# A change to a kernel

A Trainium2 kernel in raw Bass. Each change is traced through the code before it is run; then its result is given, and at the end why.

## The inputs

From the reference program:

~~~python
kernel_name = 'mk_perceiver_d2_seqx_r4_5978d6'
~~~

The reference program's inputs, by name, type and shape:

~~~text
x: float32 [2, 256, 256]
ctx_1024: float32 [2, 4096, 256]
fside_1x1xSxS2_0: float32 [1, 1, 256, 4096]
L0_xattn_Wq: float32 [256, 512]
L0_xattn_Wk: float32 [256, 512]
L0_xattn_Wv: float32 [256, 512]
L0_xattn_Wo: float32 [512, 256]
L0_xattn_bo: float32 [256]
L0_attn_Wq: float32 [256, 256]
L0_attn_Wk: float32 [256, 256]
L0_attn_Wv: float32 [256, 256]
L0_attn_Wb: float32 [256, 4]
L0_attn_Wgamma: float32 [256, 4]
L0_attn_rot_logit: float32 [4]
L0_attn_conv_q: float32 [256, 4]
L0_attn_conv_k: float32 [256, 4]
L0_attn_conv_v: float32 [256, 4]
L0_attn_o_norm_w: float32 [64]
L0_attn_Wo: float32 [256, 256]
L0_attn_frac_conv_w: float32 [4, 256, 2]
L0_attn_frac_gate_w: float32 [256, 1]
L0_attn_frac_gate_b: float32 [1]
L0_attn_mixer_norm_w: float32 [256]
L0_ffn_router_W: float32 [256, 15]
L0_ffn_router_b: float32 [15]
L0_ffn_sW1: float32 [256, 256]
L0_ffn_sb1: float32 [256]
L0_ffn_sW2: float32 [256, 256]
L0_ffn_sb2: float32 [256]
L0_ffn_eW1: float32 [15, 256, 256]
L0_ffn_eb1: float32 [15, 256]
L0_ffn_eW2: float32 [15, 256, 256]
L0_ffn_eb2: float32 [15, 256]
L1_xattn_Wq: float32 [1024, 256]
L1_xattn_Wk: float32 [1024, 256]
L1_xattn_Wv: float32 [1024, 256]
L1_xattn_Wp: float32 [256, 1024]
L1_attn_wq: float32 [256, 256]
L1_attn_bq: float32 [256]
L1_attn_wk: float32 [256, 256]
L1_attn_bk: float32 [256]
L1_attn_wv: float32 [256, 256]
L1_attn_bv: float32 [256]
L1_attn_wo: float32 [256, 256]
L1_attn_bo: float32 [256]
L1_ffn_wf: float32 [256, 256]
L1_ffn_uf: float32 [256, 256]
L1_ffn_bf: float32 [256]
L1_ffn_wi: float32 [256, 256]
L1_ffn_ui: float32 [256, 256]
L1_ffn_bi: float32 [256]
L1_ffn_wc: float32 [256, 256]
L1_ffn_uc: float32 [256, 256]
L1_ffn_bc: float32 [256]
L1_ffn_wo: float32 [256, 256]
L1_ffn_uo: float32 [256, 256]
L1_ffn_bo: float32 [256]
L1_ffn_in_c: float32 [256]
~~~

## The kernel

This version passes the check below. Parts that the changes do not touch are left out, as marked.

~~~python
from contextlib import ExitStack
import numpy as np
import concourse.bass as bass
from concourse import mybir
F32 = mybir.dt.float32
F32R = mybir.dt.float32r
I32 = mybir.dt.int32
ALU = mybir.AluOpType
ACT = mybir.ActivationFunctionType
AX = mybir.AxisListType
P = 128
FREE = 1
B, S, D, S2 = 2, 256, 256, 4096
T = B * S // P
DC = D // P
LN_EPS = 1e-5
class Core:
    def __init__(self, nc, stack):
        self.nc, self.stack = nc, stack
        self.ps = stack.enter_context(nc.psum_tensor("ps", [P, 8, 512], F32))
        self.X = self.sb("X", [P, T, D])
        self.XN = self.sb("XN", [P, T, D])
        self.XNT = self.sb("XNT", [P, DC, T * P])
        self.ident = self.sb("ident", [P, P])
        self.ones = self.sb("ones", [P, P])
# ... lines 26 to 41 left out
        self.ln_turned, self.ln_ready = self.sem("ln_turned"), self.sem("ln_ready")
# ... lines 43 to 46 left out
def start(nc, c, a):
    cleared = c.sem("ident_cleared")
    with nc.Block() as block:
        @block.sync
        def _(sync):
            load_weights(c, sync, a["wqkv0"], 0)
            load_context(c, sync, a["ctx_t"], 0, range(1))
            sync.dma_start(c.X[:, :, :], a["x"].rearrange("b (u p) d -> p (b u) d", p=P)).then_inc(c.x_in, 16)
# ... lines 55 to 59 left out
        def _(dve):
# ... lines 61 to 63 left out
        def _(pool):
            pool.memset(c.ident[:, :], 0.0).then_inc(cleared, 1)
# ... lines 66 to 83 left out
def norm_vector_moments(c, dve, k):
    if k == 0:
        dve.wait_ge(c.x_in, 16)
    for t in range(T):
        dve.bn_stats(c.stats[:, t, :], c.X[:, t, :]).then_inc(c.ln_part, 1)
# ... lines 89 to 91 left out
def norm_scalar(c, act, k):
    act.wait_ge(c.ln_var, T * (k + 1))
    act.activation(c.deviation[:, :], c.moments[:, :, 1], ACT.Sqrt, bias=c.eps[:, 0:1]).then_inc(c.ln_std, 1)
def norm_vector_rows(c, dve, k):
# ... lines 96 to 98 left out
    for t in range(T):
        dve.tensor_scalar(c.XN[:, t, :], c.X[:, t, :], c.moments[:, t, 0:1], c.inverse[:, t:t + 1],
                          ALU.subtract, ALU.mult).then_inc(c.ln_rows, 1)
def norm_vector_turned(c, dve, k, bank=0):
    dve.wait_ge(c.ln_turned, k + 1)
    dve.tensor_copy(c.XNT[:, :, :], c.ps[:, bank:bank + DC, :]).then_inc(c.ln_ready, 1)
# ... lines 105 to 110 left out
def keep_streaming(c, pe, n, bank=7):
    for _ in range(n):
        pe.matmul(c.ps[:, bank, :], c.WI[:, 0, 0, 0:P], c.WI[:, 0, :, :].rearrange("p j n -> p (j n)"),
                  start=True, stop=True)
# ... lines 115 to 125 left out
def load_bias(c, queue, bias):
    queue.dma_start(c.BIAS[:, :, :], bias.rearrange("(u p) n -> p u n", p=P)).then_inc(c.bias_in, 16)
# ... lines 128 to 131 left out
def cross_attention(nc, c, k, tag, wqkv, w_out, b_out, ctx_t, biased, heads, scale):
    PAIRS, HD = heads // 2, 64
    START = c.iterations
# ... lines 135 to 142 left out
    NP = 2 * NG
    HQ = 4
# ... lines 145 to 147 left out
    with ExitStack() as stack:
# ... lines 149 to 158 left out
        E = sb("scores", [P, NP, HQ, 2, P])
# ... lines 160 to 221 left out
        with nc.Block() as block:
            @block.sync
            def _(sync):
# ... lines 225 to 254 left out
            def _(pool):
                def sums(m, kps=NP):
                    for kp in range(1, kps):
# ... lines 258 to 260 left out
                        pool.tensor_tensor(both(SUM[:, :, :, :]), both((E[:, 0] if kp == 1 else SUM)[:, :, :, :]),
                                           both(E[:, kp, :, :, :]), ALU.add).then_inc(summed, 1)
# ... lines 263 to 274 left out
            def _(pe):
# ... lines 276 to 322 left out
                def scores(p, kp):
                    first = isinstance(p, int) and p == START
# ... lines 325 to 463 left out
                if biased:
# ... lines 465 to 477 left out
                    pe.wait_ge(c.ln_ready, k + 1)
# ... lines 479 to 483 left out
                else:
# ... lines 485 to 488 left out
                    pe.matmul(c.ps[:, 2, 0:D], c.ones[0:1, 0:P], bo[0:1, :], start=True, stop=True).then_inc(b_done, 1)
                    pe.wait_ge(c.ln_ready, k + 1)
# ... lines 491 to 502 left out
            def _(act):
                def keys_out(count, g, bank):
                    act.wait_ge(piece_done, count)
                    act.activation(KT[:, g * KG:(g + 1) * KG], c.ps[:, bank, :], ACT.Copy).then_inc(piece_kept, 1)
                def piece_out(m, which):
# ... lines 508 to 513 left out
                    else:
                        act.wait_ge(piece_done, count)
                        act.activation(VS[:, 4 * g:4 * g + 4, :].rearrange("p a n -> p (a n)"),
                                       c.ps[:, piece_bank(m, which), :], ACT.Copy).then_inc(piece_kept, 1)
                def queries_out(p):
                    act.wait_ge(q_done, p + 1)
                    act.activation(QS[:, :], c.ps[:, QUERIES, 0:S], ACT.Copy, scale=scale).then_inc(q_kept, 1)
                def scores_out(p, kp, attending):
# ... lines 522 to 524 left out
                    act.activation(both(E[:, kp, :, :, :]), scores_bank(kp), ACT.Copy).then_inc(scores_kept, 1)
                def output(m):
                    act.wait_ge(weighed, m + 1)
                    act.activation(OT[:, :], c.ps[:, OUT, :], ACT.Copy).then_inc(o_kept, 1)
                def output_last(m):
                    act.wait_ge(weighed, m + 1)
                    act.wait_ge(projected, 2 * m)
                    for h in range(2):
                        half = slice(h * S, (h + 1) * S)
                        act.activation(OT[:, half], c.ps[:, OUT, half], ACT.Copy).then_inc(
                            o_kept if h else first_kept, 1)
                def exponential(p, kp):
                    act.wait_ge(lowered, NP * p + kp + 1)
                    at = both(E[:, kp, :, :, :])
                    act.activation(at, at, ACT.Exp).then_inc(exp_done, 1)
# ... lines 540 to 568 left out
                def bias_out(kp):
                    act.wait_ge(bias_turned, kp + 1)
                    act.activation(bias_view(kp), turn_view(kp), ACT.Copy).then_inc(bias_kept, 1)
# ... lines 572 to 595 left out
            def _(dve):
# ... lines 597 to 624 left out
                def find_peaks(p):
                    dve.wait_ge(peaks_turned, p + 1)
                    dve.tensor_reduce(c.ps[:, PEAKS, 0:HQ], c.ps[:, TURNED_PEAKS, :].rearrange("p (a j) -> p a j", a=HQ),
                                      AX.X, ALU.max, negate=True).then_inc(peaks_found, 1)
# ... lines 629 to 633 left out
                def sum_late(m):
                    for j in range(2):
                        kp = LATE_SUMS + 2 * j
                        dve.wait_ge(exp_done, NP * m + kp + 2)
                        dve.tensor_tensor(LATE[j].rearrange("p n a j -> p a n j"), E[:, kp, :, :, :],
                                          E[:, kp + 1, :, :, :], ALU.add).then_inc(late_summed, 1)
# ... lines 640 to 687 left out
                if b_out is not None:
                    dve.wait_ge(b_done, 1)
                    for t in range(T):
                        dve.tensor_tensor(c.X[:, t, :], c.X[:, t, :], c.ps[:, 2, 0:D], ALU.add).then_inc(b_added, 1)
# ... lines 692 to 738 left out
def delta_rule(nc, c, k, a):
    H, HD, M = 4, 64, T * 4
    NCH = S // CH
    with ExitStack() as stack:
# ... lines 743 to 749 left out
        CW = sb("conv_w", [P, 3, DC, 4])
# ... lines 751 to 778 left out
        X = sb("inv", [P, M, P])
        XT = sb("inv_t", [P, M, P])
        PR = sb("product", [P, M, P])
# ... lines 782 to 788 left out
        FRS = sb("frac_squares", [P, T, 2])
# ... lines 790 to 846 left out
        with nc.Block() as block:
            @block.sync
            def _(sync):
# ... lines 850 to 864 left out
            def _(pe):
# ... lines 866 to 882 left out
                pe.wait_ge(c.ln_ready, k + 1)
# ... lines 884 to 1006 left out
                def attend(first, b):
                    pe.wait_ge(ut_done, B * (3 + 4 * first - 1) + b + 1)
# ... lines 1009 to 1057 left out
            def _(act):
# ... lines 1059 to 1062 left out
                for s in range(1, 3):
                    act.wait_ge(lin_done, s + 1)
                    for j in range(DC):
                        act.activation(Y[:, s, j, :], c.ps[:, 2 + 2 * s + j, :], ACT.Copy,
                                       scale=CW[:, s, j, 3:4]).then_inc(first_tap, 1)
# ... lines 1068 to 1070 left out
                act.activation(G9[:, :, 8], c.ps[:, 0, 0:T * 16].rearrange("p (t n) -> p t n", n=16)[:, :, 8],
                               ACT.Sigmoid, bias=GB[:, 0:1]).then_inc(gates_done, 1)
# ... lines 1073 to 1077 left out
                for m in range(M):
                    act.activation(U[:, m, :], bank2(6)[:, m * HD:(m + 1) * HD], ACT.Copy,
                                   scale=G9[:, m // H, m % H:m % H + 1]).then_inc(v_ready, 1)
                def next_keys_out(g):
                    act.wait_ge(piece_done, KEYS_BEFORE + g + 1)
                    act.activation(c.KT[:, g * KG:(g + 1) * KG], c.ps[:, key_bank(g), :], ACT.Copy).then_inc(piece_kept, 1)
                for t in range(T):
                    next_keys_out(t)
                    act.wait_ge(norm_sums, 1)
                    for m in range(t * H, (t + 1) * H):
                        act.activation(X[:, m, 0:HD], Q[:, m, :], ACT.Square, accum_out=NQ[:, 0, m:m + 1]).then_inc(act_step, 1)
                for s in range(2):
# ... lines 1090 to 1093 left out
                    act.activation(NS[:, s, :], NQ[:, s, :], ACT.Sqrt, bias=NEPS[:, 0:1]).then_inc(norm_roots, 1)
                for g in range(4, 6):
                    next_keys_out(g)
                for s in range(1, 3):
                    act.wait_ge(turned, s)
                    act.activation(CT[:, s - 1, :, :], c.ps[:, 2 + 2 * s:4 + 2 * s, :], ACT.Copy).then_inc(turned_kept, 1)
                act.wait_ge(turned, 3)
                act.activation(WQ[:, :, :, :, CH:3 * CH].rearrange("p u t x c -> p (u t x) c"),
                               c.ps[:, 0:2, :].rearrange("p a (y c) -> p (a y) c", c=2 * CH),
                               ACT.Copy).then_inc(turned_kept, 1)
# ... lines 1104 to 1106 left out
                for t in range(T):
                    act.activation(FR[:, t, :], bank2(0)[:, t * D:(t + 1) * D], ACT.Square,
                                   accum_out=FRS[:, t, 0:1]).then_inc(act_step, 1)
                act.wait_ge(act_step, M + T)
                act.activation(FRS[:, :, 1], FRS[:, :, 0], ACT.Sqrt, scale=1.0 / D, bias=c.eps[:, 0:1]).then_inc(norm_roots, 1)
                act.wait_ge(uw_done, 1)
                act.activation(U[:, 0:M // B, :].rearrange("p m d -> p (m d)"), c.ps[:, 2, :],
                               ACT.Copy).then_inc(uw_kept, 1)
                act.wait_ge(uw_done, 3)
                for r in range(2):
                    act.activation(w_blocks(0, r), w_rows(0, r), ACT.Copy, scale=-1.0).then_inc(uw_kept, 1)
                def squares(t):
                    for m in range(t * H, (t + 1) * H):
                        act.activation(R[:, m, :], O[:, m, :], ACT.Square, accum_out=NQ[:, 0, m:m + 1]
                                       ).then_inc(act_step, 1)
                for n in range(1, NCH):
                    there = (n % 4 ^ 1) * CH
                    row = slice(n % 4 * CH, n % 4 * CH + CH)
                    for b in range(B):
                        m = (2 * b + n // 4) * H
                        act.wait_ge(ws_done, B * (n - 1) + b + 1)
                        act.activation(by_parity(O[row, m:m + H, :]), step_of(slice(there, there + CH), b),
                                       ACT.Copy).then_inc(o_kept, 1)
                    if n == 5:
                        act.wait_ge(attn_done, B)
                        act.activation(tiles(R2[:, :, :], 0), c.ps[:, 0, :].rearrange("p (b n) -> p b n", b=B),
                                       ACT.Copy).then_inc(attn_kept, 1)
# ... lines 1134 to 1140 left out
                act.activation(early[:, 0, :, :], sums[:, 0, :, :], ACT.Sqrt, scale=1.0 / HD,
                               bias=c.eps[:, 0:1]).then_inc(norm_roots, 1)
# ... lines 1143 to 1146 left out
                act.activation(early[:, 1, :, :], sums[:, 1, :, :], ACT.Sqrt, scale=1.0 / HD,
                               bias=c.eps[:, 0:1]).then_inc(norm_roots, 1)
                for n, t in enumerate((0, 2) + LATE_TILES):
                    act.wait_ge(turned, 3 + n + 1)
                    act.activation(OT[:, :, t * P:(t + 1) * P],
                                   c.ps[:, O_BANKS[t], 0:DC * P].rearrange("p (j n) -> p j n", j=DC),
                                   ACT.Copy).then_inc(turned_kept, 1)
            @block.gpsimd
            def _(pool):
                st = Steps(pool, pool_step)
                pool.wait_ge(loads, 16 * 11)
                pool.wait_ge(c.ln_ready, k + 1)
# ... lines 1159 to 1161 left out
                for j in range(DC):
                    st.add(pool.tensor_scalar(F[:, j, :], c.XNT[:, j, :], FS[:, j:j + 1], None, ALU.mult))
                for i in range(4):
                    d = 2 ** i
                    for j in range(DC):
                        x = c.XNT[:, j, :].rearrange("p (b n) -> p b n", b=B)
# ... lines 1168 to 1183 left out
                eye = c.ident[:, :].unsqueeze(1).to_broadcast([P, H, P])
                for t in range(T - 1):
                    mats = slice(t * H, (t + 1) * H)
                    pool.wait_ge(grams_kept, 3 * t + 2)
                    for inverse in (X, XT):
# ... lines 1189 to 1201 left out
            def _(dve):
# ... lines 1203 to 1215 left out
                for s in range(3):
                    dve.wait_ge(lin_done, s + 1)
                    for i in range(4):
                        for j in range(DC):
                            lin = c.ps[:, 2 + 2 * s + j, :].rearrange("p (b n) -> p b n", b=B)
                            y = Y[:, s, j, :].rearrange("p (b n) -> p b n", b=B)
                            w = CW[:, s, j, 3 - i:4 - i]
# ... lines 1223 to 1241 left out
                for s, out in enumerate([Q, K]):
# ... lines 1243 to 1252 left out
                    st.add(dve.tensor_tensor(R[:, :, 0:32], R[:, :, 0:32], R2[:, :, 0:32], ALU.subtract))
# ... lines 1254 to 1271 left out
                dve.tensor_reduce(NQ[:, 1, :], R2[:, :, :], AX.X, ALU.add).then_inc(norm_sums, 1)
# ... lines 1273 to 1288 left out
                eye = c.ident[:, :].unsqueeze(1).to_broadcast([P, H, P])
                for t in range(T):
# ... lines 1291 to 1296 left out
                    dve.tensor_tensor(by_parity(X[:, mats, :]), src[1], by_parity(mask(2)), ALU.mult).then_inc(grams_kept, 1)
                    if t == T - 1:
                        dve.wait_ge(grams_kept, 3 * t + 2)
                        dve.wait_ge(x_kept, 2 * t)
                        for inverse in (X, XT):
# ... lines 1302 to 1304 left out
                for lev in range(4):
                    def take(t):
                        mats = slice(t * H, (t + 1) * H)
                        dve.wait_ge(x_done, T * lev + t + 1)
                        if lev < 3:
                            dve.tensor_tensor(X[:, mats, :], X[:, mats, :], heads(c.ps[:, 4 + t % 2, :], P),
# ... lines 1311 to 1313 left out
                    for t in range(T):
                        mats = slice(t * H, (t + 1) * H)
                        dve.wait_ge(p_done, T * lev + t + 1)
                        dve.tensor_tensor(PR[:, mats, :], heads(c.ps[:, 2 + t % 2, :], P), mask(4 + lev),
# ... lines 1318 to 1329 left out
                st.alone(dve.tensor_tensor(c.X[:, :, :], c.X[:, :, :], FR[:, :, :], ALU.add))
# ... lines 1331 to 1371 left out
                for n, t in reversed(list(enumerate(LATE_TILES))):
# ... lines 1373 to 1379 left out
                dve.tensor_reduce(NQ[:, 0, t * H:(t + 1) * H], R2[:, t * H:(t + 1) * H, :], AX.X, ALU.add).then_inc(norm_sums, 1)
# ... lines 1381 to 1388 left out
                for n, t in enumerate((0, 2) + LATE_TILES):
                    dve.wait_ge(core_done, n + 1)
                    st.add(dve.tensor_tensor(c.X[:, t, :], c.X[:, t, :], c.ps[:, 2 + t, 0:D], ALU.add))
                st.after()
def before():
    n = 15
    return np.ascontiguousarray(np.broadcast_to(np.tril(np.ones((n, n), np.float32), -1), (P, n, n)))
def experts(nc, c, k, a):
    N, TOP = 15, 3
    E = N + 1
    with ExitStack() as stack:
# ... lines 1400 to 1405 left out
        B1 = sb("b1", [P, E, DC])
        B2 = sb("b2", [E, D])
        RW = sb("router_w", [P, DC, N])
        RB = sb("router_b", [1, N])
        TRI = sb("before", [P, N, N])
        PR = sb("probs", [P, T, N])
        MX = sb("max", [P, T])
        SM = sb("sum", [P, T])
        GT = sb("greater", [P, T, N, N])
        EQ = sb("equal", [P, T, N, N])
        RK = sb("rank", [P, T, N])
        CW = sb("weights", [P, T, E])
        CWT = sb("weights_t", [E, T * P])
        HT = sb("hidden", [P, 2, DC, T * P])
        XS = sb("x_parts", [P, 2, DC, T * P], F32R)
        W1S = sb("w1_parts", [P, 2, 2, DC, D], F32R)
        W2S = sb("w2_parts", [P, 2, 2, DC, D], F32R)
        HS = sb("hidden_parts", [P, 2, 2, DC, T * P], F32R)
        TERMS = ((0, 0), (0, 1), (1, 0))
        x_high, x_low = sem("x_high"), sem("x_low")
        w_high, w_low, h_high, h_low = sem("w_high"), sem("w_low"), sem("h_high"), sem("h_low")
        small_in, weights_in = sem("small_in"), [sem("weights_in_a"), sem("weights_in_b")]
        logits, maxima, exps, step = sem("logits"), sem("maxima"), sem("exps"), sem("step")
        cw_ready, cw_turned, cw_t, b2_done = sem("cw_ready"), sem("cw_turned"), sem("cw_t"), sem("b2_done")
        hidden, relu, relu_dve, added = sem("hidden"), sem("relu"), sem("relu_dve"), sem("added")
        y_done = [sem("y_done_a"), sem("y_done_b")]
        def load_expert(queue, e, s, to, what):
            queue.dma_start(to[:, s, :, :], what[bass.ds(e, 1), :, :, :].rearrange(
                "o p j n -> p (o j) n")).then_inc(weights_in[s], 16)
        def split_hidden(eng, i, s):
            for j in range(DC):
                eng.wait_ge(h_high, 4 * i + 2 * s + j + 1)
                eng.tensor_tensor(HS[:, s, 1, j, :], HT[:, s, j, :], HS[:, s, 0, j, :].bitcast(F32),
                                  ALU.subtract).then_inc(h_low, 1)
        WEIGHTS = [(W1, W1S, a["moe_w1"]), (W2, W2S, a["moe_w2"])]
        with nc.Block() as block:
            @block.sync
            def _(sync):
# ... lines 1444 to 1455 stand in the diff
                                 (TRI[:, :, :], a["moe_before"]), (B1[:, :, :], a["moe_b1"]), (B2[:, :], a["moe_b2"])]:
                    act.dma_start(to, what).then_inc(small_in, 16)
                norm_scalar(c, act, k)
                def split_weights(i, layer, s):
                    raw, parts, _ = WEIGHTS[layer]
                    act.wait_ge(weights_in[s], 32 * i + 32)
# ... lines 1462 to 1479 stand in the diff
                                       bias=B1[:, s, j:j + 1]).then_inc(relu, 1)
# ... lines 1481 to 1486 stand in the diff
                    act.wait_ge(y_done[s], i)
                    act.activation(HT[:, s, 0, :], c.ps[:, 2 * s, :], ACT.Relu,
                                   bias=B1[:, bass.ds(i * 2 + s, 1), 0]).then_inc(relu, 1)
                    act.wait_ge(relu, 2 * DC + 2 * i - 2 + s + 1)
                    act.activation(HS[:, s, 0, 0, :], HT[:, s, 0, :], ACT.Copy).then_inc(h_high, 1)
                    act.wait_ge(relu_dve, 2 * i - 2 + s + 1)
                    act.activation(HS[:, s, 0, 1, :], HT[:, s, 1, :], ACT.Copy).then_inc(h_high, 1)
                def experts_out(i, more):
                    split_weights(i, 1, 0)
                    hidden_out(i, 0)
                    split_weights(i, 1, 1)
                    if more:
                        split_weights(i + 1, 0, 0)
# ... lines 1500 to 1506 stand in the diff
                experts_out(E // 2 - 1, False)
            @block.tensor
# ... lines 1509 to 1527 stand in the diff
                                                 stop=(n == len(TERMS) - 1 and m == DC - 1))
                    last.then_inc(hidden, 1)
                def outputs(i, s):
                    pe.wait_ge(h_low, i * 4 + 2 * s + 2)
                    pe.wait_ge(w_low, 4 * i + 2 + s + 1)
                    for t in range(T):
                        for n, (h, w) in enumerate(TERMS):
                            for m in range(DC):
                                last = pe.matmul(c.ps[:, 4 + 2 * s + t // 2, t % 2 * D:(t % 2 + 1) * D],
# ... lines 1537 to 1565 stand in the diff
                    next_hidden(i, 0)
# ... lines 1567 to 1587 stand in the diff
            def _(dve):
                st = Steps(dve, step)
                norm_vector_moments(c, dve, k)
                norm_vector_rows(c, dve, k)
                norm_vector_turned(c, dve, k)
                dve.wait_ge(x_high, 1)
                dve.tensor_tensor(XS[:, 1, :, :], c.XNT[:, :, :], XS[:, 0, :, :].bitcast(F32),
                                  ALU.subtract).then_inc(x_low, 1)
# ... lines 1596 to 1601 stand in the diff
                                           ALU.mult))
                one = PR[:, :, :].unsqueeze(3).to_broadcast([P, T, N, N])
                other = PR[:, :, :].unsqueeze(2).to_broadcast([P, T, N, N])
                tri = TRI[:, :, :].unsqueeze(1).to_broadcast([P, T, N, N])
                dve.wait_ge(small_in, 16 * 5)
                st.add(dve.tensor_tensor(EQ[:, :, :, :], other, one, ALU.is_equal))
                st.add(dve.tensor_tensor(GT[:, :, :, :], other, one, ALU.is_gt))
                st.after()
                st.alone(dve.tensor_tensor(EQ[:, :, :, :], EQ[:, :, :, :], tri, ALU.mult))
                st.alone(dve.tensor_tensor(GT[:, :, :, :], GT[:, :, :, :], EQ[:, :, :, :], ALU.add))
# ... lines 1612 to 1625 stand in the diff
                                                 scalar=CW[:, t, bass.ds(i * 2 + s, 1)], in1=c.X[:, t, :],
                                                 op0=ALU.mult, op1=ALU.add).then_inc(added, 1)
                def hidden_low(i, s):
                    dve.wait_ge(hidden, i * 2 + s + 1)
# ... lines 1630 to 1638 stand in the diff
                    hidden_low(i, 0)
# ... lines 1640 to 1646 stand in the diff
def head_lanes():
    return np.ascontiguousarray((np.arange(P)[:, None] // 16 == np.arange(8)[None, :]).astype(np.float32))
def quantised_attention(nc, c, k, a):
    HW = 16
    NA = 4 * 2 * HW
    with ExitStack() as stack:
        def sb(name, shape, dt=F32):
            return stack.enter_context(nc.sbuf_tensor(f"quant_{name}", shape, dt))
        def sem(name):
            return c.sem(f"quant_{name}")
        WI, WS = c.WI, c.WS
        BV = sb("b", [P, 4, DC])
        IND = sb("head_lanes", [P, 8])
        IB = sb("ident_bf", [P, P], BF16)
        WIT = sb("w_int_t", [P, 4, DC, D], BF16)
        XI = sb("x_int", [P, DC, T * P], BF16)
        QF = sb("q_float", [P, 3, DC, T * P])
        QI = sb("q_int", [P, 3, DC, T * P], BF16)
        TMP = sb("rounding", [P, DC * T * P])
        BS = sb("b_scale", [P, 4, DC])
        BI = sb("b_int", [P, 4, DC])
        BT = sb("b_tmp", [P, 4, DC])
        COL = sb("max_col", [P, 4])
        MR = sb("max_row", [4, 1])
        DG = sb("max_diag", [4, 4])
        G = c.ps[:, 0, P:P + 12]
        GI = sb("maxima_inverse", [P, 12])
        SC = sb("scalars", [P, 16])
# ... lines 1675 to 1693 left out
        ident_done, products, scores = sem("ident"), sem("products"), sem("scores")
# ... lines 1695 to 1698 left out
        with nc.Block() as block:
            @block.sync
            def _(sync):
# ... lines 1702 to 1707 left out
            def _(pool):
                pool.tensor_copy(IB[:, :], c.ident[:, :]).then_inc(ident_done, 1)
            @block.scalar
            def _(act):
                norm_scalar(c, act, k)
                for n in range(4):
                    act.wait_ge(w_turned, n + 1)
                    act.activation(WIT[:, n, :, :].rearrange("p i n -> p (i n)"), psb[:, (2 + n) * 1024:(2 + n) * 1024 + 512],
                                   ACT.Copy).then_inc(w_kept, 1)
                act.wait_ge(v_turned, 1)
                act.activation(VT[:, :, :].rearrange("p t n -> p (t n)"), psb[:, 2 * 1024:3 * 1024], ACT.Copy).then_inc(v_kept, 1)
                act.wait_ge(a_turned, 1)
                act.activation(AIT[:, :, :].rearrange("p j n -> p (j n)"), psb[:, 4 * 1024:5 * 1024], ACT.Copy).then_inc(a_kept, 1)
            @block.tensor
            def _(pe):
                calls = [0]
                def gather(n, to, streaming):
                    g = calls[0]
                    calls[0] += 1
                    keep_streaming(c, pe, streaming, 1)
                    pe.wait_ge(col, g + 1)
                    pe.transpose(c.ps[0:n, 0, 0:P], COL[:, 0:n], c.ident[:, :]).then_inc(turned, 1)
                    keep_streaming(c, pe, n, 1)
                    pe.wait_ge(diag, g + 1)
                    pe.matmul(G[:, to:to + n], c.ones[0:n, 0:P], DG[0:n, 0:n], start=True, stop=True).then_inc(spread, 1)
# ... lines 1733 to 1738 left out
                keep_streaming(c, pe, 4)
# ... lines 1740 to 1742 left out
                keep_streaming(c, pe, 5)
# ... lines 1744 to 1746 left out
                pe.wait_ge(c.ln_ready, k + 1)
                gather(1, 0, 6)
                keep_streaming(c, pe, 8, 1)
# ... lines 1750 to 1758 left out
                keep_streaming(c, pe, 18, 1)
                for ts in range(4):
                    keep_streaming(c, pe, 1, 1)
# ... lines 1762 to 1786 left out
                keep_streaming(c, pe, 6, 1)
# ... lines 1788 to 1793 left out
                keep_streaming(c, pe, 3, 1)
# ... lines 1795 to 1800 left out
                for j in range(DC):
                    pe.wait_ge(o_float, j + 1)
                    for t in range(T):
                        last = pe.transpose(c.ps[:, 2 + t // 2, t % 2 * D + j * P:t % 2 * D + (j + 1) * P],
                                            OF[:, j, t * P:(t + 1) * P], c.ident[:, :])
# ... lines 1806 to 1808 left out
            def _(dve):
# ... lines 1810 to 1812 left out
                def gather(n, at, beside=None):
# ... lines 1814 to 1816 left out
                    if n == 1:
                        dve.tensor_reduce(DG[0:1, 0:1], c.ps[0:1, 0, 0:P], AX.X, ALU.max).then_inc(diag, 1)
                    else:
                        do(dve.tensor_reduce(MR[0:n, :], c.ps[0:n, 0, 0:P], AX.X, ALU.max))
                        dve.tensor_scalar(DG[0:n, 0:n], c.ident[0:n, 0:n], MR[0:n, 0:1], None,
# ... lines 1822 to 1826 left out
                def column(n, src):
                    return dve.tensor_reduce(COL[:, n:n + 1], src, AX.X, ALU.max, apply_absolute_value=True)
                def quantise(out, src, factor, n, shape):
                    tmp = TMP[:, 0:shape]
                    do(dve.tensor_scalar(tmp, src, factor, ROUND, ALU.mult, ALU.add))
                    return dve.tensor_scalar(out, tmp, ROUND, float(n), ALU.subtract, ALU.min)
                def whole(x, y, r, up=False):
                    do(dve.tensor_scalar(y, x, BIG, None, ALU.min))
                    st.add(dve.tensor_tensor(x, x, y, ALU.subtract))
                    do(dve.tensor_scalar(r, y, BIG, BIG, ALU.add, ALU.subtract))
                    do(dve.tensor_tensor(y, r, y, ALU.is_lt if up else ALU.is_gt))
                    do(dve.tensor_tensor(r, r, y, ALU.add if up else ALU.subtract))
# ... lines 1839 to 1842 left out
                dve.wait_ge(c.ln_ready, k + 1)
                column(0, c.XNT[:, :, :].rearrange("p j n -> p (j n)")).then_inc(col, 1)
# ... lines 1845 to 1847 left out
                quantise(XI[:, :, :].rearrange("p j n -> p (j n)"), c.XNT[:, :, :].rearrange("p j n -> p (j n)"),
                         inv_x, 127, DC * T * P).then_inc(x_int, 1)
                dve.wait_ge(loads, 16 * 2)
                def biases(lo, hi, scale):
# ... lines 1852 to 1855 left out
                    do(dve.tensor_tensor(BT[:, lo:hi, :], BT[:, lo:hi, :], BI[:, lo:hi, :], ALU.subtract))
                    do(dve.tensor_scalar(BI[:, lo:hi, :], BI[:, lo:hi, :], ROUND, ROUND, ALU.add, ALU.subtract))
# ... lines 1858 to 1904 left out
                for s_ in range(2):
                    st.add(dve.tensor_tensor(A[:, s_::2, :], A[:, s_::2, :], RM[:, :, :], ALU.subtract))
# ... lines 1907 to 1912 left out
                do(dve.tensor_scalar(y1, z2, ROUND, ROUND, ALU.add, ALU.subtract))
                do(dve.tensor_tensor(y2, y1, z2, ALU.is_gt))
                do(dve.tensor_tensor(y1, y1, y2, ALU.subtract))
# ... lines 1916 to 1929 left out
                def round_values():
                    st.after()
                    dve.tensor_scalar(QI[:, 2, :, :].rearrange("p j n -> p (j n)"), v_rounding, ROUND, 127.0,
                                      ALU.subtract, ALU.min).then_inc(q_int, 1)
# ... lines 1934 to 1977 left out
                for half in range(2):
                    dve.wait_ge(o_turned, half + 1)
                    tokens = c.X[:, 2 * half:2 * half + 2, :].rearrange("p u n -> p (u n)")
                    st.add(dve.tensor_tensor(tokens, tokens, c.ps[:, 2 + half, :], ALU.add))
                st.after()
def recurrent(nc, c, k, a, out):
    FG, IG, CG, OG = range(4)
    with ExitStack() as stack:
# ... lines 1986 to 1989 left out
        W, U, BV = c.cell_w, c.cell_u, c.cell_b
        BU = sb("first_b", [P, 3, DC])
# ... lines 1992 to 1999 left out
        o_sums, o_out, o_turned, added = sem("o_sums"), sem("o_out"), sem("o_turned"), sem("added")
        def gate_sums(gate, t, j):
            return c.ps[:, 2 + 3 * t + GATES.index(gate), j * S:(j + 1) * S]
        with nc.Block() as block:
            @block.sync
            def _(sync):
                for half in range(2):
                    sync.wait_ge(added, 2 * half + 2)
                    sync.dma_start(out[half, :, :].rearrange("(u p) d -> p u d", p=P),
                                   c.X[:, 2 * half:2 * half + 2, :]).then_inc(stored, 16)
                sync.wait_ge(stored, 16 * 2)
            @block.tensor
            def _(pe):
                pe.wait_ge(loads, 16 * 3)
                keep_streaming(c, pe, 12, 0)
                norm_tensor(c, pe, k, bank=6)
                keep_streaming(c, pe, 5, 0)
                pe.wait_ge(c.ln_ready, k + 1)
# ... lines 2018 to 2054 left out
            def _(act):
# ... lines 2056 to 2058 left out
                for t in range(B):
                    for n, gate in enumerate(GATES):
                        act.wait_ge(sums, 3 * t + n + 1)
                        for j in range(DC):
                            act.activation(F[:, gate, j, :], gate_sums(gate, t, j),
                                           ACT.Tanh if gate == CG else ACT.Sigmoid,
                                           bias=(BV if t else BU)[:, gate, j:j + 1]).then_inc(gates, 1)
                for j in range(DC):
                    act.wait_ge(o_sums, j + 1)
                    act.activation(H[:, j, :], c.ps[:, j, :], ACT.Tanh,
                                   bias=BV[:, OG, j:j + 1]).then_inc(o_out, 1)
            @block.vector
            def _(dve):
# ... lines 2072 to 2092 left out
                for t in range(T):
                    dve.wait_ge(o_turned, t + 1)
                    dve.tensor_tensor(c.X[:, t, :], c.X[:, t, :], c.ps[:, 2 + t, 0:D], ALU.add).then_inc(added, 1)
                dve.wait_ge(added, T)
def build(nc, a, out, stages=range(6)):
    with ExitStack() as stack:
        c = Core(nc, stack)
        first = ExitStack()
# ... lines 2101 to 2122 left out
                c.BIAS = c.sb("bias", [P, 2, S2])
# ... lines 2124 to 2173 left out
~~~

## The check

Each version is built for the chip and then run in the instruction-level simulator with its race detector on. The run must end, and the outputs must be finite and agree with the reference within bounds. A version can fail by a data race, a semaphore race, a deadlock, NaN or inf, wrong values, a read of memory that it has not written, or a refusal by the build. The simulator fills memory that was never written with NaN and refuses most reads of bytes that still belong to an earlier tile.

## Change 1, to the kernel above

~~~diff
--- before.py
+++ after.py
@@ -1444,12 +1444,15 @@
                 for s in range(2):
                     for raw, _, what in WEIGHTS:
                         load_expert(sync, s, s, raw, what)
-                load_bias(c, sync, a["fside"])
-                with sync.Fori(1, E // 2) as i:
+                def load_pair(i):
                     for layer, (raw, _, what) in enumerate(WEIGHTS):
                         for s in range(2):
                             sync.wait_ge(w_low, 4 * i - 4 + 2 * layer + s + 1)
                             load_expert(sync, i * 2 + s, s, raw, what)
+                load_pair(1)
+                load_bias(c, sync, a["fside"])
+                with sync.Fori(2, E // 2) as i:
+                    load_pair(i)
             @block.scalar
             def _(act):
                 for to, what in [(RW[:, :, :], a["moe_router"]), (RB[:, :], a["L0_ffn_router_b"].unsqueeze(0)),
@@ -1462,18 +1465,7 @@
                     if not (isinstance(i, int) and i == 0):
                         act.wait_ge(y_done[s] if layer else hidden, i if layer else 2 * i - 1 + s)
                     act.activation(parts[:, s, 0, :, :], raw[:, s, :, :], ACT.Copy).then_inc(w_high, 1)
-                split_weights(0, 0, 0)
-                split_weights(0, 0, 1)
-                act.wait_ge(c.ln_ready, k + 1)
-                act.activation(XS[:, 0, :, :], c.XNT[:, :, :], ACT.Copy).then_inc(x_high, 1)
-                split_weights(0, 1, 0)
-                split_weights(0, 1, 1)
-                act.wait_ge(maxima, 1)
-                for t in range(T):
-                    act.activation(PR[:, t, :], c.ps[:, 7, t * 16:t * 16 + N], ACT.Exp, bias=MX[:, t:t + 1],
-                                   accum_out=SM[:, t:t + 1]).then_inc(exps, 1)
-                act.wait_ge(small_in, 16 * 5)
-                for s in range(2):
+                def first_hidden(s):
                     act.wait_ge(hidden, s + 1)
                     for j in range(DC):
                         act.activation(HT[:, s, j, :], c.ps[:, 2 * s + j, :], ACT.Relu,
@@ -1481,6 +1473,20 @@
                     for j in range(DC):
                         act.wait_ge(relu, DC * s + j + 1)
                         act.activation(HS[:, s, 0, j, :], HT[:, s, j, :], ACT.Copy).then_inc(h_high, 1)
+                split_weights(0, 0, 0)
+                act.wait_ge(c.ln_ready, k + 1)
+                act.activation(XS[:, 0, :, :], c.XNT[:, :, :], ACT.Copy).then_inc(x_high, 1)
+                split_weights(0, 0, 1)
+                split_weights(0, 1, 0)
+                split_weights(0, 1, 1)
+                act.wait_ge(small_in, 16 * 5)
+                first_hidden(0)
+                act.wait_ge(maxima, 1)
+                for t in range(T):
+                    act.activation(PR[:, t, :], c.ps[:, 7, t * 16:t * 16 + N], ACT.Exp, bias=MX[:, t:t + 1],
+                                   accum_out=SM[:, t:t + 1]).then_inc(exps, 1)
+                split_weights(1, 0, 0)
+                first_hidden(1)
                 def hidden_out(i, s):
                     act.wait_ge(hidden, i * 2 + s + 1)
                     act.wait_ge(h_low, 4 * i - 4 + 2 * s + 2)
@@ -1500,7 +1506,6 @@
                     hidden_out(i, 1)
                     if more:
                         split_weights(i + 1, 0, 1)
-                split_weights(1, 0, 0)
                 split_weights(1, 0, 1)
                 with act.Fori(1, E // 2 - 1) as i:
                     experts_out(i, True)
@@ -1509,19 +1514,22 @@
             def _(pe):
                 keep_streaming(c, pe, 9)
                 norm_tensor(c, pe, k)
-                keep_streaming(c, pe, 5)
-                pe.wait_ge(c.ln_ready, k + 1)
-                pe.wait_ge(small_in, 16 * 5)
-                for t in range(T):
-                    for i in range(DC):
-                        pe.matmul(c.ps[:, 7, t * 16:t * 16 + N], c.XNT[:, i, t * P:(t + 1) * P], RW[:, i, :],
-                                  start=(i == 0), stop=False)
-                    last = pe.matmul(c.ps[:, 7, t * 16:t * 16 + N], c.ones[0:1, 0:P], RB[:, :], start=False, stop=True)
-                last.then_inc(logits, 1)
-                def hidden_sums(i, s):
+                keep_streaming(c, pe, 9)
+                def route():
+                    pe.wait_ge(small_in, 16 * 5)
+                    for t in range(T):
+                        for i in range(DC):
+                            pe.matmul(c.ps[:, 7, t * 16:t * 16 + N], c.XNT[:, i, t * P:(t + 1) * P], RW[:, i, :],
+                                      start=(i == 0), stop=False)
+                        last = pe.matmul(c.ps[:, 7, t * 16:t * 16 + N], c.ones[0:1, 0:P], RB[:, :],
+                                         start=False, stop=True)
+                    last.then_inc(logits, 1)
+                def hidden_sums(i, s, first=False):
                     pe.wait_ge(w_low, 4 * i + s + 1)
                     for j in range(DC):
-                        for n, (w, x) in enumerate(TERMS):
+                        for n, (x, w) in enumerate(TERMS):
+                            if first and n == 2 and j == 0:
+                                pe.wait_ge(x_low, 1)
                             for m in range(DC):
                                 last = pe.matmul(c.ps[:, 2 * s + j, :], W1S[:, s, w, m, j * P:(j + 1) * P],
                                                  XS[:, x, m, :], start=(n == m == 0),
@@ -1537,29 +1545,33 @@
                                                  HS[:, s, h, m, t * P:(t + 1) * P], W2S[:, s, w, m, :],
                                                  start=(n == m == 0), stop=(n == len(TERMS) - 1 and m == DC - 1))
                     last.then_inc(y_done[s], 1)
-                pe.wait_ge(x_low, 1)
-                for s in range(2):
-                    hidden_sums(0, s)
-                outputs(0, 0)
-                pe.wait_ge(exps, T)
-                outputs(0, 1)
-                pe.wait_ge(cw_ready, 2)
-                for t in range(T):
-                    last = pe.transpose(c.ps[0:E, 0, t * P:(t + 1) * P], CW[:, t, :], c.ident[:, :])
-                last.then_inc(cw_turned, 1)
-                pe.wait_ge(cw_t, 1)
-                for t in range(T):
-                    last = pe.matmul(c.ps[:, 2 + t // 2, t % 2 * D:(t % 2 + 1) * D], CWT[:, t * P:(t + 1) * P],
-                                     B2[:, :], start=True, stop=True)
-                last.then_inc(b2_done, 1)
+                def turn_shares():
+                    pe.wait_ge(cw_ready, 2)
+                    pe.wait_ge(h_low, 4 * (E // 2 - 1) + 2)
+                    for t in range(T):
+                        last = pe.transpose(c.ps[0:E, 0, t * P:(t + 1) * P], CW[:, t, :], c.ident[:, :])
+                    last.then_inc(cw_turned, 1)
+                def output_bias():
+                    pe.wait_ge(cw_t, 1)
+                    pe.wait_ge(h_low, 4 * (E // 2 - 1) + 4)
+                    for t in range(T):
+                        last = pe.matmul(c.ps[:, 2 + t // 2, t % 2 * D:(t % 2 + 1) * D], CWT[:, t * P:(t + 1) * P],
+                                         B2[:, :], start=True, stop=True)
+                    last.then_inc(b2_done, 1)
                 def next_hidden(i, s):
                     pe.wait_ge(h_low, 4 * i - 4 + 2 * s + 2)
                     hidden_sums(i, s)
                 def next_outputs(i, s):
-                    pe.wait_ge(added, (i * 2 + s) * T)
+                    pe.wait_ge(added, (i * 2 + s - 1) * T)
                     outputs(i, s)
+                pe.wait_ge(x_high, 1)
+                hidden_sums(0, 0, True)
+                route()
+                hidden_sums(0, 1)
+                outputs(0, 0)
                 next_hidden(1, 0)
-                pe.wait_ge(added, T)
+                pe.wait_ge(exps, T)
+                outputs(0, 1)
                 next_hidden(1, 1)
                 next_outputs(1, 0)
                 with pe.Fori(2, E // 2) as i:
@@ -1567,21 +1579,28 @@
                     next_outputs(i - 1, 1)
                     next_hidden(i, 1)
                     next_outputs(i, 0)
+                turn_shares()
                 next_outputs(E // 2 - 1, 1)
+                output_bias()
             @block.gpsimd
             def _(pool):
                 pool.memset(CW[:, :, N:E], 1.0).then_inc(cw_ready, 1)
+                def split_weight(i, layer, s):
+                    raw, parts, _ = WEIGHTS[layer]
+                    pool.wait_ge(w_high, 4 * i + 2 * layer + s + 1)
+                    pool.tensor_tensor(parts[:, s, 1, :, :], raw[:, s, :, :], parts[:, s, 0, :, :].bitcast(F32),
+                                       ALU.subtract).then_inc(w_low, 1)
                 def split_weights(i, layer):
-                    raw, parts, _ = WEIGHTS[layer]
                     for s in range(2):
-                        pool.wait_ge(w_high, 4 * i + 2 * layer + s + 1)
-                        pool.tensor_tensor(parts[:, s, 1, :, :], raw[:, s, :, :], parts[:, s, 0, :, :].bitcast(F32),
-                                           ALU.subtract).then_inc(w_low, 1)
+                        split_weight(i, layer, s)
                 split_weights(0, 0)
                 split_weights(0, 1)
-                for s in range(2):
-                    split_hidden(pool, 0, s)
-                with pool.Fori(1, E // 2) as i:
+                split_weight(1, 0, 0)
+                pool.wait_ge(h_low, DC)
+                split_hidden(pool, 0, 1)
+                split_weight(1, 0, 1)
+                split_weights(1, 1)
+                with pool.Fori(2, E // 2) as i:
                     split_weights(i, 0)
                     split_weights(i, 1)
             @block.vector
@@ -1596,6 +1615,7 @@
                 dve.wait_ge(logits, 1)
                 dve.tensor_reduce(MX[:, :], c.ps[:, 7, 0:T * 16].rearrange("p (t n) -> p t n", n=16)[:, :, 0:N],
                                   AX.X, ALU.max, negate=True).then_inc(maxima, 1)
+                split_hidden(dve, 0, 0)
                 dve.wait_ge(exps, T)
                 st.alone(dve.reciprocal(SM[:, :], SM[:, :]))
                 st.alone(dve.tensor_tensor(PR[:, :, :], PR[:, :, :], SM[:, :].unsqueeze(2).to_broadcast([P, T, N]),
@@ -1612,14 +1632,12 @@
                 st.alone(dve.tensor_reduce(RK[:, :, :], GT[:, :, :, :], AX.X, ALU.add))
                 dve.scalar_tensor_tensor(out=CW[:, :, 0:N], in0=RK[:, :, :], scalar=TOP - 0.5, in1=PR[:, :, :],
                                          op0=ALU.is_lt, op1=ALU.mult).then_inc(cw_ready, 1)
-                dve.wait_ge(cw_turned, 1)
-                dve.tensor_copy(CWT[:, :], c.ps[0:E, 0, :]).then_inc(cw_t, 1)
-                dve.wait_ge(b2_done, 1)
-                for t in range(T):
-                    dve.tensor_tensor(c.X[:, t, :], c.X[:, t, :], c.ps[:, 2 + t // 2, t % 2 * D:(t % 2 + 1) * D], ALU.add).then_inc(added, 1)
                 def add(i, s):
                     dve.wait_ge(y_done[s], i + 1)
-                    dve.wait_ge(added, i * (2 * T) + T + s * T)
+                    if isinstance(i, int) and i == s == 0:
+                        dve.wait_ge(cw_ready, 2)
+                    else:
+                        dve.wait_ge(added, i * (2 * T) + s * T)
                     for t in range(T):
                         dve.scalar_tensor_tensor(out=c.X[:, t, :],
                                                  in0=c.ps[:, 4 + 2 * s + t // 2, t % 2 * D:(t % 2 + 1) * D],
@@ -1630,9 +1648,10 @@
                     dve.tensor_scalar(HT[:, s, 1, :], c.ps[:, 2 * s + 1, :], B1[:, bass.ds(i * 2 + s, 1), 1], 0.0,
                                       ALU.add, ALU.max).then_inc(relu_dve, 1)
                     split_hidden(dve, i, s)
+                dve.wait_ge(h_low, 2 * DC)
+                hidden_low(1, 0)
                 add(0, 0)
                 add(0, 1)
-                hidden_low(1, 0)
                 hidden_low(1, 1)
                 add(1, 0)
                 with dve.Fori(2, E // 2) as i:
@@ -1640,7 +1659,14 @@
                     add(i - 1, 1)
                     hidden_low(i, 1)
                     add(i, 0)
+                dve.wait_ge(cw_turned, 1)
+                dve.tensor_copy(CWT[:, :], c.ps[0:E, 0, :]).then_inc(cw_t, 1)
                 add(E // 2 - 1, 1)
+                dve.wait_ge(b2_done, 1)
+                dve.wait_ge(added, E * T)
+                for t in range(T):
+                    dve.tensor_tensor(c.X[:, t, :], c.X[:, t, :], c.ps[:, 2 + t // 2, t % 2 * D:(t % 2 + 1) * D],
+                                      ALU.add).then_inc(added, 1)
 BF16 = mybir.dt.bfloat16
 ROUND = 1.5 * 2.0 ** 23
 BIG = 2.0 ** 23
~~~

### Trace

1. Hunks, in order.
- sync: `load_pair(1)` is peeled off, `load_bias` follows it, and the loop starts at 2 (raw W1/W2, `w_low`, `weights_in`).
- act: `first_hidden(s)` is a new function. The order becomes split (0,0,0), `x_high`, the other splits, `first_hidden(0)`, exps, split (1,0,0), `first_hidden(1)`, split (1,0,1).
- pe: routing moves after `hidden_sums(0, 0, True)`. TERMS unpacks as `(x, w)`. The share transposes (bank 0) and output bias (banks 2, 3) move to the end, and the `added` thresholds drop by T.
- pool: `split_weight` is factored out. Pool keeps only `split_hidden(pool, 0, 1)`, and pair 1 is peeled.
- dve: `split_hidden(dve, 0, 0)` comes after maxima. The bias add goes last, and `hidden_low(1, 0)` precedes `add(0, 0)`.

2. Sync. `load_pair(1)` waits for `w_low` 1, 2, 3, 4; the first loop trip waits for 5, 6, 7, 8; i=7 waits for 25 to 28. Each `w_low` follows the matching `w_high`, so both readers of that raw slot are done. Can two pairs mix on `weights_in[s]`? Pair 1's first load of slot 0 needs `w_low` 1, which follows act's wait for 32 there, so both pair 0 loads had landed in full. Pair 2's needs `w_low` 5, after act's wait for 64. Waits at whole multiples of 32 are therefore clean.

3. Is the first read of XS and the next write of banks 0, 1 on pe ordered, now that its `ln_ready` wait is gone? `pe.wait_ge(x_high, 1)` replaces it. Act raises `x_high` after `act.wait_ge(c.ln_ready, k + 1)`, which dve raises on completing its copy of banks 0, 1 into XNT. So bank reads, XNT and XS[:,0] are all covered for `hidden_sums` and `route`.

4. TERMS is ((0,0),(0,1),(1,0)). With `(x, w)`, n=1 reads x high and w low, covered by `w_low` ≥ s+1. At n=2, x is low and w high; `if first and n == 2 and j == 0: pe.wait_ge(x_low, 1)` precedes the first XS[:,1] read. The same three products are summed, in another order. `start=(n == m == 0)` still opens each bank's group alone.

5. Start-up cycle check.
- Act: w_high 1, x_high, w_high 2, 3, 4; then `hidden` 1.
- Pe: hidden_sums(0,0) needs w_low 1 and x_low, which dve raises straight after x_high; then route raises logits.
- Dve: maxima, then `split_hidden(0,0)` needs h_high 1, 2, which act raises in `first_hidden(0)` before waiting for maxima. No cycle there.
- Act: exps, then split (1,0,0) needs weights_in[0] ≥ 64 and hidden ≥ 2·1−1+0 = 1. Sync reaches W2 slot 0 once w_low is 3, raised by pool from w_high 3 alone.
- Pool: w_low 5 after w_high 5, then h_low 2 from dve, then h_high 3, 4 from `first_hidden(1)`, whose hidden 2 needs only route and w_low 2.
This advances on every engine.

6. Could pool and dve increments of `h_low` be confused? Dve raises 1, 2; `pool.wait_ge(h_low, DC)` holds pool to 3, 4; `dve.wait_ge(h_low, 2 * DC)` holds dve before 5, 6. The increments form one order, so pe's wait for 2 is met by dve's only.

7. HT, first trips. `hidden_low(1,0)` writes HT[:,0,1]; its earlier readers were act (dve saw h_high 2) and dve itself. `hidden_low(1,1)` writes HT[:,1,1], read by act and pool; dve's wait for h_low 4 covers pool and, through it, act. Act's HT[:,1,0] write in `hidden_out(1,1)` waits h_low ≥ 4. HS slots are rewritten only after `act.wait_ge(y_done[s], i)`. The relu threshold for (1,0) is 4+0+0+1 = 5, matching four first-pair increments plus its own.

8. Weight slots: W1S slot 0 is rewritten after hidden 1, slot 1 after hidden 2; W2S after `y_done[s]` 1. Pool's low part follows the corresponding w_high 5 to 8, hence the same guards.

9. Bank 7 is used by keep_streaming, route, and outputs(0,1), which writes banks 6, 7. The readers of the logits are dve (maxima) and act (exps, after maxima). `pe.wait_ge(exps, T)` now stands directly before `outputs(0, 1)`, so both are finished. The PSUM page of the Trainium skill makes any two engines on one bank and quadrant a collision, so an order is necessary here, and this wait gives it. Meanwhile `next_hidden(1,0)` writes banks 0, 1 under h_low ≥ 2, after act's reads, with w_low 5.

10. `added` now counts experts alone up to 64; the bias adds come after that. next_outputs(1,0) waits 4: add(0,0) has left banks 4, 5. For (1,1) the wait is 8: add(0,1) has left 6, 7. For (7,0) it is 52, thirteen adds through (6,0); for (7,1) 56, through (6,1). On dve, add(0,1) waits 4, add(1,0) 8, add(1,1) 12, add(7,1) 60; each equals all preceding increments. add(0,0) instead waits cw_ready 2, which covers both pool's memset column and dve's CW. Its X contents come from before the stage, and no other printed engine reads X here.

11. First and middle trips after start. Dve's hidden_low(1,0) needs hidden 3, which pe produces before waiting for exps; act's hidden_out(1,0) supplies h_high 5, then h_high 6 after relu_dve 1. Then add(0,0), add(0,1); pe has outputs(0,1) once h_low is 4. hidden_low(1,1) needs hidden 4, then add(1,0) needs y_done[0] 2, for which pe wants added 4, h_low 6 and w_low 7; w_high 7 is raised by act after y_done[0] 1. At i=2, hidden_low waits hidden 5, issued before next_outputs(1,1). The order agrees on all engines; i=7 repeats it.

12. The tail. turn_shares waits h_low 30, so act and dve have left banks 0, 1; the transposes fill rows 0:16 of bank 0, 512 fp32, one bank. Dve finishes add(7,0), which does not depend on the share transposes, then copies CWT and raises cw_t. Pe meanwhile does outputs(7,1) under added 56. output_bias waits cw_t and h_low 32, freeing banks 2, 3; B2 is covered by route's small_in wait. Dve waits y_done[1] 8, then b2_done, then `added` ≥ 16·4 = 64, and adds the bias. Is the last read-modify-write of X safe on one engine? The VectorE page of the Trainium skill says the DRAIN after every DVE op does not make a same-engine read-after-write safe; the wait for 64 does.

13. B1 readers: act waits small_in 80 before `first_hidden(0)`, and dve waits for it before the TRI comparisons, ahead of hidden_low. The total added to X is the same sum with the bias last, so only rounding moves. No new tile or operand kind appears; the new dve `split_hidden` works in SBUF only.

14. Weighing: no fault was found. The riskiest new access is outputs(0,1) into bank 7 after reordered routing, closed by `pe.wait_ge(exps, T)`; next is the shared `h_low`, closed by `pool.wait_ge(h_low, DC)` and `dve.wait_ge(h_low, 2 * DC)`. The Block's closing synchronisation and the helper `Steps` are not printed. The forecast is that the version passes.

Verdict before the run: it passes the check (chance of passing: 90 in 100).

### Result

The version passed the check. It also gave the right result on a Trainium2 chip.

## Why change 1 passed

A near version failed with a semaphore race:

~~~text
SemaphoreRace: Pool (I-5117) increments semaphore 201:moe_h_low from 2 to 3 and is not ordered after PE (I-4842)'s wait for it >= 2, which can be met by DVE (I-5176) (incremented it to 1), DVE (I-5178) (incremented it to 2) and also by DVE (I-5176) (incremented it to 1) and this update: on hardware the wait may pass after either.
~~~

From that version to this one:

~~~diff
--- before.py
+++ after.py
@@ -1597,4 +1597,5 @@
                 split_weights(0, 1)
                 split_weight(1, 0, 0)
+                pool.wait_ge(h_low, DC)
                 split_hidden(pool, 0, 1)
                 split_weight(1, 0, 1)
@@ -1648,4 +1649,5 @@
                                       ALU.add, ALU.max).then_inc(relu_dve, 1)
                     split_hidden(dve, i, s)
+                dve.wait_ge(h_low, 2 * DC)
                 hidden_low(1, 0)
                 add(0, 0)
~~~

The place that could most easily break is `h_low` for the first pair. The change splits its increments between two engines: `split_hidden(dve, 0, 0)` gives 1 and 2, `split_hidden(pool, 0, 1)` gives 3 and 4. Pe's `pe.wait_ge(h_low, i * 4 + 2 * s + 2)` for `outputs(0, 0)` asks for 2 and must mean both Vector parts.

In the near version Pool waited for `w_high` and `h_high` before this increment, but nothing ordered it after PE's wait or after DVE's second increment of `h_low`. Its message says PE's wait for 2 could be met by DVE's two increments, or by DVE's first and Pool's. In the second case `HS[:, 0, 1, 1, :]` could be read before it is written (not run). PE (I-4842) is likely the wait of `outputs(0, 0)`.

`pool.wait_ge(h_low, DC)` orders Pool's first increment after 2. `dve.wait_ge(h_low, 2 * DC)` does the same at the next handover: DVE's 5 and 6 follow Pool's 4, so a wait for 4 keeps its meaning. The message does not name this second pair.

Before the change Pool alone gave 1 to 4, and DVE's 5 and 6 came behind `dve.wait_ge(cw_turned, 1)`, which pe raised after `outputs(0, 1)` had waited for 4.

The rule, that a wait must not be meetable by different increments, comes from the message.

The trace in hindsight. Step 6 decided it: the three batches of `h_low` increments, 1 and 2 on dve, 3 and 4 on pool, 5 and 6 on dve, form one order through the two added waits. The recount agrees: DC is 2, so the waits are for 2 and 4. The `added` thresholds of step 10 (52, 56, 60) and the tail values of step 12 (30, 32, 64) also recount correctly. The closing step mentions the unprinted `Steps` helper and Block end; the pass settles these for the check, and the right result on the chip was reported too.

To carry over. When a change divides one semaphore's increments between engines, check that every threshold can be met by one set of increments only, as it is when each engine's batch is ordered after the count the previous batch ends on, or after the waits for that count and lower ones.
